# A change to a kernel

A Trainium2 kernel in raw Bass. Each change is traced through the code before it is run; then its result is given, and at the end why.

## The inputs

The reference program's inputs, by name, type and shape:

~~~text
L0_attn_x: float32 [8, 1024, 256]
L0_attn_W_dt: float32 [256, 256]
L0_attn_b_dt: float32 [256]
L0_attn_W_B: float32 [8, 256]
L0_attn_W_C: float32 [8, 256]
L0_attn_A_log: float32 [256, 8]
L0_attn_D_param: float32 [256]
L0_ffn_gate_w: float32 [15, 256]
L0_ffn_fc1_w: float32 [15, 512, 256]
L0_ffn_fc1_b: float32 [15, 512]
L0_ffn_geglu_mult: float32 [15, 256]
L0_ffn_fc2_w: float32 [15, 256, 256]
L0_ffn_fc2_b: float32 [15, 256]
L0_ffn_s_fc1_w: float32 [1024, 256]
L0_ffn_s_fc1_b: float32 [1024]
L0_ffn_s_geglu_mult: float32 [512]
L0_ffn_s_fc2_w: float32 [256, 512]
L0_ffn_s_fc2_b: float32 [256]
~~~

## The kernel

This version passes the check below. Parts that the changes do not touch are left out, as marked.

~~~python
from contextlib import ExitStack
import concourse.bass as bass
from concourse import mybir
F32 = mybir.dt.float32
I32 = mybir.dt.int32
U32 = mybir.dt.uint32
BF16 = mybir.dt.bfloat16
ALU = mybir.AluOpType
ACT = mybir.ActivationFunctionType
AX = mybir.AxisListType
ds = bass.ds
P = 128
# ... lines 13 to 19 left out
SEG = 10
# ... lines 21 to 25 left out
def model_kernel(nc, x, W_dt_t, b_dt, W_bc_t, A_log, D_param, gate_t, fc1_t, fc1_b, mult_t, fc2_t,
                 fc2_b, s_fc1_t, s_fc1_b, s_mult, s_fc2_t, s_fc2_b, out):
    NB, T, D = x.shape
# ... lines 29 to 31 left out
    TOK = NB * T
# ... lines 33 to 40 left out
    GT = 4
    GROUPS = TILES // GT
    def group_rows(t, g):
        return t[ds(g * (GT * P), GT * P), :].rearrange("(p i) d -> p i d", i=GT)
# ... lines 45 to 47 left out
    x_mid = nc.dram_tensor("x_mid", (TOK, D), F32, kind="Internal").ap()
# ... lines 49 to 52 left out
    with ExitStack() as ctx:
        def sb(name, shape, dt=F32):
            return ctx.enter_context(nc.sbuf_tensor(name, shape, dt))
# ... lines 56 to 63 left out
        def wait(eng, signal, count):
            if not isinstance(count, int) or count > 0:
                eng.wait_ge(signal, count)
# ... lines 67 to 87 left out
        def sems(name, n=2):
            return [sem(f"{name}{i}") for i in range(n)]
        bank = ctx.enter_context(nc.psum_tensor("bank", [P, 8, 512], F32))
        arena_x = sb("arena_x", [P, KD * TOK])
        arena_dt = sb("arena_dt", [P, KD * TOK])
        xT = arena_x[:, :].rearrange("p (k t) -> p k t", k=KD)
        dtT = arena_dt[:, :].rearrange("p (k t) -> p k t", k=KD)
        w1 = arena_dt[:, 0:KD * E * 2 * F].rearrange("p (k e f) -> p k (e f)", k=KD, e=E)
        w2 = arena_x[:, 0:KD * E * D].rearrange("p (k e f) -> p k (e f)", k=KD, e=E)
        b1 = arena_x[:, KD * E * D:KD * E * D + E * 2 * F]
# ... lines 98 to 105 left out
        G1 = 10
        group_of = [j * GROUPS // G1 for j in range(G1)]
        group_of += [g for g in range(GROUPS) if g not in group_of]
        def shared_expert(phase_sb, weights, g0, n, to, summed_up=None):
            sh = Memory()
            def sb(name, shape):
                return phase_sb(f"{name}_from{g0}", shape)
            sw1, sb1, sw2, sb2 = weights
            xm = [sb(f"xm{s}", [P, GT, D]) for s in range(2)]
# ... lines 115 to 118 left out
            (xa_turned, xaT_made, gate_done, x_done, gelu_made, glu_made, o_done, bias_in, acc_made) = [sem(name) for name in (
                "xa_turned", "xaT_made", "gate_done", "x_done", "gelu_made", "glu_made", "o_done", "bias_in",
                "acc_made")]
            xa_loaded, xm_loaded, stored = sems("xa_loaded"), sems("xm_loaded"), sems("sh_stored")
            sh.stored = stored
            def load_xa(sp, j, s):
                wait(sp, xa_turned, j - 1)
                sp.dma_start(xa[s][:], group_rows(x_norm, group_of[j + g0])).then_inc(xa_loaded[s], 16)
            def load_xm(sp, j, s):
                if not isinstance(j, int) or j > 1:
                    sp.wait_ge(stored[s], (j - s) * 8)
                sp.dma_start(xm[s][:], group_rows(x_mid, group_of[j + g0])).then_inc(xm_loaded[s], 16)
            def store(sp, j, s):
                if summed_up is None:
                    sp.wait_ge(acc_made, 2 * (j + 1))
                else:
                    summed_up(sp, j)
                sp.dma_start(group_rows(to, group_of[j + g0]), xm[s][:]).then_inc(stored[s], 16)
            def move(sp, j, s):
# ... lines 138 to 141 left out
                load_xm(sp, j, s)
            def move_last(sp):
                for j in (n - 2, n - 1):
                    store(sp, j, j % 2)
                for s in range(2):
                    sp.wait_ge(stored[s], 16 * len(range(s, n, 2)))
            def products(pe, weights_ready):
# ... lines 149 to 170 left out
                def fc2(j, s):
                    pe.wait_ge(glu_made, KS * (j + 1))
                    for p in range(2):
                        wait(pe, acc_made, 2 * (j - 1) + p + 1)
# ... lines 175 to 202 left out
            def glu_part(dve, j, s, i):
# ... lines 204 to 208 left out
                dve.scalar_tensor_tensor(sglu[s][:, i, :], bank[:, 2 * (i % 2) + 1, :], sb1[:, i:i + 1],
                                         sgel[i % 2][:], ALU.add, ALU.mult).then_inc(glu_made, 1)
# ... lines 211 to 213 left out
            def add_out(dve, j, s):
                dve.wait_ge(xm_loaded[s], (j - s) * 8 + 16)
                dve.tensor_tensor(xm[s][:], xm[s][:], sb2[:].unsqueeze(1).to_broadcast([P, GT, D]), ALU.add)\
                   .then_inc(bias_in, 1)
                dve.wait_ge(bias_in, j + 1)
                for p in range(2):
                    dve.wait_ge(o_done, 2 * j + p + 1)
                    dve.tensor_tensor(xm[s][:, 2 * p:2 * p + 2, :], xm[s][:, 2 * p:2 * p + 2, :],
                                      bank[:, 6 + p, :].rearrange("p (i d) -> p i d", i=2), ALU.add)\
                       .then_inc(acc_made, 1)
            sh.load_xm, sh.store, sh.xm, sh.acc_made = load_xm, store, xm, acc_made
# ... lines 225 to 227 left out
        with ExitStack() as part:
            def sb(name, shape, dt=F32):
                return part.enter_context(nc.sbuf_tensor(name, shape, dt))
# ... lines 231 to 237 left out
            def sb(name, shape, dt=F32):
                return weights_part.enter_context(nc.sbuf_tensor(name, shape, dt))
# ... lines 240 to 245 left out
            def sb(name, shape, dt=F32):
                return load_part.enter_context(nc.sbuf_tensor(name, shape, dt))
# ... lines 248 to 251 left out
            stats = [sb(f"stats{s}", [P, GT, 6]) for s in range(2)]
# ... lines 253 to 258 left out
            bc_kept, bc_sent = sem("bc_kept"), sems("bc_sent", 4)
# ... lines 260 to 263 left out
            x_loaded, skip_stored = sems("x_loaded", 4), sems("skip_stored", 4)
# ... lines 265 to 270 left out
            with nc.Block() as block:
                @block.sync
                def _(sp):
                    sp.dma_start(wdt[:], W_dt_t.rearrange("(k p) e -> p k e", p=P)).then_inc(c_loaded, 16)
                    sp.dma_start(wbc[:], W_bc_t.rearrange("(k p) n -> p k n", p=P)).then_inc(c_loaded, 16)
                    sp.dma_start(dbc[:], D_param.partition_broadcast(P)).then_inc(c_loaded, 16)
# ... lines 277 to 279 left out
                    def load(g, c):
                        sp.dma_start(xin[c][:], group_rows(x_rows, g)).then_inc(x_loaded[c], 16)
# ... lines 282 to 286 left out
                    def step(it, c, g):
# ... lines 288 to 290 left out
                        sp.dma_start(group_rows(x_skip, g), xin[c][:]).then_inc(skip_stored[c], 16)
# ... lines 292 to 301 left out
                def _(pool):
# ... lines 303 to 314 left out
                    def rstds(g, s):
# ... lines 316 to 318 left out
                        pool.tensor_scalar(rstd[s][:], meanvar[s][:, :, 1], EPS, None, ALU.add).then_inc(eps_added, 1)
# ... lines 320 to 322 left out
                        pool.tensor_tensor(rstd[s][:], rstd[s][:], minus_half[:].to_broadcast([P, GT]), ALU.pow)\
# ... lines 324 to 327 left out
                    def add_skip(g, c):
                        pool.wait_ge(dx_made, g + 1)
                        pool.tensor_tensor(xin[c][:], xin[c][:], dx[c % 2][:], ALU.add).then_inc(skip_made, 1)
                    def add_log(j, s):
# ... lines 332 to 335 left out
                        pool.tensor_tensor(dt_j, dt_j, mag[s][:], ALU.add).then_inc(sp_made, 1)
# ... lines 337 to 351 left out
                def _(dve):
                    def measure(g, c):
# ... lines 354 to 357 left out
                        for i in range(GT):
                            dve.bn_stats(stats[s][:, i, :], xin[c][:, i, :]).then_inc(stats_made, 1)
# ... lines 360 to 362 left out
                        for i in range(GT):
                            last = dve.bn_aggr(meanvar[s][:, i, :], stats[s][:, i, :])
                        last.then_inc(aggregated, 1)
                    def times_d(g, s):
                        dve.wait_ge(xn_made, g + 1)
                        wait(dve, skip_made, g - 1)
                        dve.tensor_tensor(dx[s][:], xn[s][:], dbc[:].unsqueeze(1).to_broadcast([P, GT, D]), ALU.mult)\
                           .then_inc(dx_made, 1)
                    def positive(j, s):
                        dve.wait_ge(projected, j + 1)
                        settle(dve)
                        for e in range(KD):
                            last = dve.tensor_scalar(dtT[:, e, ds(j * CH, CH)], bank[:, 2 * s + e, :], bdt[:, e:e + 1],
                                                     0.0, ALU.add, ALU.max)
# ... lines 377 to 447 left out
                def _(act):
# ... lines 449 to 456 left out
                    def normalise(g, c):
# ... lines 458 to 462 left out
                        for i in range(GT):
                            last = act.activation(xn[s][:, i, :], xin[c][:, i, :], ACT.Identity, bias=off[s][:, i:i + 1],
# ... lines 465 to 498 left out
            gT = arena_x[:, :].rearrange("p (k b t) -> p k b t", k=KD, b=NB)
            dtT4 = arena_dt[:, :].rearrange("p (k b t) -> p k b t", k=KD, b=NB)
            fast_part = ExitStack()
            def sb(name, shape, dt=F32):
                return fast_part.enter_context(nc.sbuf_tensor(name, shape, dt))
# ... lines 504 to 523 left out
            b_loaded = sems("b_loaded", BUFS)
# ... lines 525 to 529 left out
            acc_loaded, acc_stored = sems("acc_loaded"), sems("acc_stored")
            dt_tanh, dt_made, g_made = sem("dt_tanh"), sem("dt_made"), sem("g_made")
            UNITS = NB * N
            with nc.Block() as block:
                @block.scalar
                def _(act):
# ... lines 536 to 539 left out
                    def make_dt(b):
                        act.wait_ge(dt_tanh, b + 1)
                        act.activation(dtT4[:, :, b, :], dtT4[:, :, b, :], ACT.Identity, bias=dt_mid[:, 0:1],
# ... lines 543 to 555 left out
                    def scale_y(j, q):
                        b, n = j // N, j % N
                        order = ON_ACT.index(q)
                        act.wait_ge(turned, BY_PE * j + q + 1)
                        wait(act, y_summed, BY_ACT * (j - 2) + order + 1)
                        for i, t in enumerate(STEPS[q]):
                            at = (t - 4) * D
                            last = act.activation(scaled[j % 2][:, at:at + D],
# ... lines 564 to 600 left out
                def _(pool):
# ... lines 602 to 604 left out
                    def add_square(j):
                        b, n = j // N, j % N
                        pool.wait_ge(sq_taken, j + 1)
                        if n > 0:
                            wait(pool, sq_made, b * (N - 1) + n - 1)
                            pool.tensor_tensor(sq[b % 2][:], sq[b % 2][:], sq_one[j % 2][:], ALU.add).then_inc(sq_made, 1)
                    times_dt(0, 1)
                    for j in range(UNITS):
                        b, n = j // N, j % N
                        for hf in range(2):
# ... lines 615 to 620 left out
                            pool.tensor_tensor(
                                state[j % STATES][:, :, here], gT[:, :, b, here],
                                b_all[j % BUFS][:, here].unsqueeze(1).to_broadcast([P, KD, TH]), ALU.mult).then_inc(u_made, 1)
# ... lines 624 to 630 left out
                def _(pe):
                    def turn(j, q):
# ... lines 633 to 635 left out
                        elif q == 1:
                            wait(pe, y_added, BY_DVE * j)
                        elif q == 4:
# ... lines 639 to 677 left out
                def _(dve):
# ... lines 679 to 687 left out
                    def scan(j, k):
# ... lines 689 to 691 left out
                        dve.tensor_tensor_scan(h, decay(k), h, 0.0, ALU.mult, ALU.add).then_inc(scanned, 1)
                    def add_y(j, q):
                        b, n = j // N, j % N
                        order = ON_DVE.index(q)
# ... lines 696 to 699 left out
                        for i, t in enumerate(STEPS[q]):
                            last = dve.scalar_tensor_tensor(
                                y_acc[b % 2][:, t, :], bank[:, TURN + (BY_PE * j + q) % 2, i * D:(i + 1) * D],
                                c_tok[:, b * TB + t, n:n + 1], y_acc[b % 2][:, t, :], ALU.mult, ALU.add)
                        last.then_inc(y_added, 1)
                    def take_sum(b):
                        dve.wait_ge(y_summed, BY_ACT * N * (b + 1))
                        flat = y_acc[b % 2][:].rearrange("p t d -> p (t d)")
                        for at, n, which in ((4 * D, 2 * D, SUM), (6 * D, D, SUM_SQ)):
                            dve.tensor_tensor(flat[:, at:at + n], flat[:, at:at + n], bank[:, which, 0:n], ALU.add)\
# ... lines 710 to 731 left out
                def _(sp):
# ... lines 733 to 739 left out
                    def store(b):
                        sp.wait_ge(y_added, (b + 1) * (N * BY_DVE))
                        sp.wait_ge(sum_taken, (b + 1) * BY_ACT)
                        sp.dma_start(rows_of(x_mid, b), halves(y_acc[b % 2])).then_inc(acc_stored[b % 2], 16)
                    def load_b(j):
                        b, n = j // N, j % N
                        wait(sp, u_made, 2 * (j - BUFS + 1))
                        sp.dma_start(b_all[j % BUFS][:], bc_rows[n, b * T:(b + 1) * T].partition_broadcast(P))\
# ... lines 748 to 765 left out
            with nc.If(rescaled > 0):
                nc.all_engine_barrier()
                scan_part = ExitStack()
                def sb(name, shape, dt=F32):
                    return scan_part.enter_context(nc.sbuf_tensor(name, shape, dt))
# ... lines 771 to 782 left out
                z_made, tanh_z, dA_made, scanned = sems("z_made"), sems("tanh_z"), sems("dA_made"), sems("scanned")
# ... lines 784 to 800 left out
                with nc.Block() as block:
# ... lines 802 to 812 left out
                    def _(pool):
                        def body(it, s, seg, L):
                            wait(pool, scanned[s], it)
                            z = rows(dA[s], L)
                            for k in range(KD):
                                last = pool.tensor_tensor(
                                    z[:, k], dtT4[:, k, :, ds(seg * SEG, L)].unsqueeze(1).to_broadcast([P, N, NB, L]),
                                    a_neg[:, k, :].unsqueeze(2).unsqueeze(3).to_broadcast([P, N, NB, L]), ALU.mult)
# ... lines 821 to 860 left out
                    def _(dve):
                        dve.tensor_copy(pick[:], ident[0:2 * N, 0:2 * N].unsqueeze(2).to_broadcast([2 * N, 2 * N, P]))\
# ... lines 863 to 865 left out
                        def body(it, s, seg, L):
                            at = ds(seg * SEG, L)
                            uu, cc = rows(u, L), rows(hc, L)
                            dve.wait_ge(b_spread, seg + 1)
                            for k in range(KD):
                                for half_no in range(2):
                                    n0 = half_no * HN
                                    last = dve.tensor_tensor(
                                        uu[:, k, n0:n0 + HN], gT[:, k, :, at].unsqueeze(1).to_broadcast([P, HN, NB, L]),
# ... lines 875 to 886 left out
                            dve.tensor_tensor(grid(h0), grid(t1), u3[:, :, :, 0], ALU.add).then_inc(h0_made, 1)
# ... lines 888 to 891 left out
                            dve.tensor_reduce(norm2[:], bank[:, 4, 0:W].rearrange("p (r b) -> p b r", r=R), AX.X,
                                              ALU.add).then_inc(norm2_made, 1)
                            dve.wait_ge(norm_made, seg + 1)
                            dve.tensor_scalar(norm[:], norm[:], 1e-8, None, ALU.add).then_inc(eps_in, 1)
# ... lines 896 to 900 left out
                            dve.tensor_tensor(u3[:, :, :, 0], grid(h0), scale[:].unsqueeze(1).to_broadcast([P, R, NB]),
# ... lines 902 to 904 left out
                            dve.tensor_tensor_scan(h[:, 0:W * L], dA[s][:, 0:W * L], u[:, 0:W * L], 0.0, ALU.mult,
                                                   ALU.add).then_inc(scanned[s], 1)
# ... lines 907 to 917 left out
                            for k in range(KD):
                                last = dve.tensor_reduce(gT[:, k, :, at], cc[:, k].rearrange("p n b t -> p b t n"), AX.X,
                                                         ALU.add)
# ... lines 921 to 926 left out
                def sb(name, shape, dt=F32):
                    return turn_part.enter_context(nc.sbuf_tensor(name, shape, dt))
                ycp = sb("ycp", [P, KD, P])
                xs = sb("xs", [P, D])
                x2 = sb("x2", [P, D])
                y_copied, y_turned, xs_loaded, x2_made, x2_stored = (
                    sem("y_copied"), sem("y_turned"), sem("xs_loaded"), sem("x2_made"), sem("x2_stored"))
                with nc.Block() as block:
                    @block.sync
                    def _(sp):
                        def body(i):
# ... lines 938 to 940 left out
                            sp.dma_start(x_mid[ds(i * P, P), :], x2[:]).then_inc(x2_stored, 16)
# ... lines 942 to 959 left out
                    def _(dve):
                        def body(i):
                            dve.wait_ge(xs_loaded, 16 * (i + 1))
                            dve.wait_ge(y_turned, i + 1)
                            wait(dve, x2_stored, 16 * i)
                            dve.tensor_tensor(x2[:], xs[:], bank[:, 0, 0:D], ALU.add).then_inc(x2_made, 1)
                        rounds(dve, TILES, body)
                turn_part.close()
                end_phase()
        with ExitStack() as part:
            def sb(name, shape, dt=F32):
                return part.enter_context(nc.sbuf_tensor(name, shape, dt))
            weight = sb("weight", [P, TILES, TOPK])
            row_i = sb("row_i", [P, TILES, TOPK], I32)
            tile_expert = sb("tile_expert", [1, XT], I32)
            tile_row = sb("tile_row", [P, 2], I32)
            owner = sb("owner", [P, 2])
            b2 = sb("b2", [P, E * D])
            shared_weights = (sb("sw1", [P, KD, 2 * FS]), sb("sb1", [P, 2 * KS]), sb("sw2", [P, KS, D]),
                              sb("sb2", [P, D]))
            sw1, sb1, sw2, sb2 = shared_weights
            route_part = ExitStack()
# ... lines 982 to 988 stand in the diff
            over = arena_x[:, left:left + E * TILES].rearrange("p (e i) -> p e i", e=E)
            all_logits = arena_dt[:, left:left + TILES * (E + 1)].rearrange("p (i e) -> p i e", e=E + 1)
            gate = sb("gate", [P, KD, E])
            xnT = [sb(f"xnT{c}", [P, KD, GN]) for c in range(4)]
            stats = [sb(f"statsb{c}", [P, GT, 6]) for c in range(2)]
            meanvar = [sb(f"meanvarb{c}", [P, GT, 2]) for c in range(4)]
            rstd = [sb(f"rstdb{c}", [P, GT]) for c in range(4)]
            minus_mean = [sb(f"minus_meanb{c}", [P, GT]) for c in range(2)]
            off = [sb(f"offb{c}", [P, GT]) for c in range(4)]
            best = [sb(f"best{c}", [P, GT, 8]) for c in range(2)]
            best_at = [sb(f"best_at{c}", [P, GT, 8], U32) for c in range(2)]
            all_best = sb("all_best", [P, TILES, TOPK])
            best_f = [sb(f"best_f{c}", [P, GT, TOPK]) for c in range(2)]
            spare = late + 6 * GD
            logitT = arena_x[0:E, spare:spare + GN]
            spare += GN
            CHOSEN = GT * TOPK * E
            def chosen_like(at):
                return arena_x[:, at:at + CHOSEN].rearrange("p (i k e) -> p i k e", i=GT, k=TOPK)
# ... lines 1008 to 1010 left out
            earlier = arena_x[:, spare:spare + P]
            spare += P
            taken = [arena_x[:, spare + c * GT * E:spare + (c + 1) * GT * E].rearrange("p (i e) -> p i e", i=GT)
                     for c in range(2)]
            assert spare + 2 * GT * E <= late + E * 2 * F
            seen = [sb(f"seen{c}", [P, GT, E]) for c in range(2)]
            row_f = sb("row_f", [P, GT, E])
            picked = sb("picked", [P, GT, TOPK])
            ek = weight
            z_sum = sb("z_sum", [P, TILES])
            s_sum = z_sum
            first_row = sb("first_row", [P, E])
            ints = sb("ints", [P, TILES * TOPK], I32)
            choice_i = ints[:].rearrange("p (i k) -> p i k", k=TOPK)
            choice_all = sb("choice_all", [P, TILES, TOPK])
            step_f = sb("step_f", [P, TILES])
            two_f = sb("two_f", [P, 2])
            counted = sb("counted", [P, E])
            n_tiles = sb("n_tiles", [P, E])
            tiles_to = sb("tiles_to", [P, E])
            past = sb("past", [P, 2, E])
# ... lines 1032 to 1045 stand in the diff
                "st_made", "ag_made", "ep_made", "mean_turned", "rs_made", "off_made", "xn2_made", "xn2_turned",
                "xnT_made")]
            logits_done, logitT_made, logits_turned, logits_kept, best_made, at_made, index_made = [sem(n) for n in (
                "logits_done", "logitT_made", "logits_turned", "logits_kept", "best_made", "at_made", "index_made")]
            chosen_made, taken_made, seen_made, ranked, rank_read, row_step, rows_made = [sem(n) for n in (
                "chosen_made", "taken_made", "seen_made", "ranked", "rank_read", "row_step", "rows_made")]
            gate_done, x_done, gelu_made, glu_made, o_done, bias_in, acc_made = [sem(n) for n in (
                "gate_done", "x_done", "gelu_made", "glu_made", "o_done", "bias_in", "acc_made")]
            consts_made, earlier_made, pads_made, junk_made, cleared = [sem(n) for n in (
                "consts_made", "earlier_made", "pads_made", "junk_made", "cleared")]
            counts_done, table_step, shift_made, exp_made = [sem(n) for n in (
                "counts_done", "table_step", "shift_made", "exp_made")]
            c_sent = sems("c_sent", 4)
            SLOTS_ALL = G1 * KS
            FIRST, LAST = -4, SLOTS_ALL + 2
            def turn_slot(g):
                return 5 * g // 2 - 3
            def routed_at(q):
                return [g for g in range(GROUPS) if turn_slot(g) == q]
            def last_shared_upto(g):
# ... lines 1066 to 1087 stand in the diff
                    sp.dma_start(sw1[:], s_fc1_t.rearrange("(k p) f -> p k f", p=P)).then_inc(s_loaded, 16)
                    with nc.allow_non_contiguous_dma(reason="small constants, once"):
                        sp.dma_start(sb1[:], s_fc1_b.rearrange("(k p) -> p k", p=P)).then_inc(s_loaded, 16)
                        sp.dma_start(smul[:], s_mult.rearrange("(k p) -> p k", p=P)).then_inc(s_loaded, 16)
                    sp.dma_start(sw2[:], s_fc2_t.rearrange("(k p) f -> p k f", p=P)).then_inc(s_loaded, 16)
# ... lines 1093 to 1114 stand in the diff
                        c = g % 4
                        pool.wait_ge(ag_made, g + 1)
                        wait(pool, xn2_made, g - 3)
                        pool.tensor_scalar(rstd[c][:], meanvar[c][:, :, 1], EPS, None, ALU.add).then_inc(ep_made, 1)
                        pool.wait_ge(ep_made, g + 1)
                        pool.tensor_scalar(minus_mean[c % 2][:], meanvar[c][:, :, 0], -1.0, None, ALU.mult)\
                            .then_inc(mean_turned, 1)
                        pool.tensor_tensor(rstd[c][:], rstd[c][:], minus_half[:].to_broadcast([P, GT]), ALU.pow)\
                            .then_inc(rs_made, 1)
                        pool.wait_ge(mean_turned, g + 1)
                        pool.wait_ge(rs_made, g + 1)
                        pool.tensor_tensor(off[c][:], minus_mean[c % 2][:], rstd[c][:], ALU.mult).then_inc(off_made, 1)
                    def scatter(g):
                        pool.wait_ge(rows_made, g + 1)
                        for t in range(g * GT, (g + 1) * GT):
                            wait(pool, c_sent[t % 4], 48 * (t // 4))
                            for k in range(TOPK):
                                pool.indirect_dma_start(
                                    out=row_table, out_offset=bass.IndirectOffsetOnAxis(ap=row_i[:, t, k:k + 1], axis=0),
# ... lines 1134 to 1164 left out
                def _(pe):
                    def turn(g):
                        pe.wait_ge(xn2_made, g + 1)
                        wait(pe, xnT_made, g)
                        for k in range(KD):
                            for i in range(GT):
                                last = pe.transpose(bank[:, 4 + k, i * P:(i + 1) * P], xn2[g % 2][:, i, k * P:(k + 1) * P],
# ... lines 1172 to 1193 left out
                    def fc1(q):
                        j, i = q // KS, q % KS
                        xT_j = xnT[group_of[j] % 4]
                        pe.wait_ge(xnT_made, group_of[j] + 1)
# ... lines 1198 to 1207 left out
                    def fc2(j, p):
                        pe.wait_ge(glu_made, KS * (j + 1))
                        wait(pe, acc_made, 2 * j + p)
# ... lines 1211 to 1218 left out
                    for q in range(FIRST, LAST):
# ... lines 1220 to 1225 left out
                        for g in routed_at(q - 4):
                            rank(g)
                        j, i = q // KS, q % KS
                        if q == 0:
                            pe.wait_ge(s_loaded, 80)
                            pe.wait_ge(s_scaled, 1)
                        if 0 <= q < SLOTS_ALL:
                            fc1(q)
                        if j >= 1 and i < 2:
                            fc2(j - 1, i)
                        if turn_slot(GROUPS - 1) + 5 == q:
                            pe.wait_ge(rank_read, GROUPS)
                            pe.matmul(bank[:, 7, 64:64 + E], ones[:], seen[0][:, 0, :], start=True, stop=True)\
                              .then_inc(counts_done, 1)
                @block.scalar
                def _(act):
                    w1_rows = fc1_t.rearrange("(k p) e f -> p k (e f)", p=P)
                    w2_rows = fc2_t.rearrange("(k p) e d -> p k (e d)", p=P)
# ... lines 1244 to 1255 stand in the diff
                        act.wait_ge(xn2_turned, g + 1)
                        wait(act, logits_done, g - 3)
                        wait(act, x_done, KS * (last_shared_upto(g - 4) + 1))
                        act.activation(xnT[g % 4][:], bank[:, 4:6, :], ACT.Copy).then_inc(xnT_made, 1)
                    def copy_logits(g):
                        act.wait_ge(logits_done, g + 1)
                        wait(act, logits_turned, g)
                        act.activation(logitT, bank[0:E, 3, :], ACT.Copy).then_inc(logitT_made, 1)
                    def gelu(q):
                        i = q % KS
                        act.wait_ge(gate_done, q + 1)
                        wait(act, glu_made, q)
                        act.activation(sgel[:], bank[:, 2 * (q % 2), :], ACT.Gelu,
                                       bias=sb1[:, KS + i:KS + i + 1]).then_inc(gelu_made, 1)
                    def load_b1(m):
                        at = ds(m * B1P, B1P)
                        act.dma_start(b1[:, at], b1_row[at].partition_broadcast(P)).then_inc(w_loaded, 16)
                    act.preload_act_table_set("gelu_and_others")
                    for q in range(FIRST, LAST):
                        for g in routed_at(q):
                            copy_xnT(g)
                        for g in routed_at(q - 1):
                            copy_logits(g)
                        if q == 0:
                            act.wait_ge(s_loaded, 80)
                            act.dma_start(wmul[:], mult_t.rearrange("(k p) e -> p k e", p=P)).then_inc(w2_loaded, 16)
                        if 0 <= q < SLOTS_ALL:
                            gelu(q)
                        for g in routed_at(q + 1):
                            normalise(g)
# ... lines 1286 to 1301 stand in the diff
                            act.wait_ge(rows_made, GROUPS)
                            load_b1(3)
                    act.preload_act_table_set("exp_and_others")
                    act.wait_ge(shift_made, 2)
                    act.activation(all_logits[:, :, 0:E], all_logits[:, :, 0:E], ACT.Exp).then_inc(exp_made, 1)
                    act.activation(ek[:], ek[:], ACT.Exp).then_inc(exp_made, 1)
                    act.wait_ge(w_loaded, 16 * W_LOADS)
# ... lines 1309 to 1317 stand in the diff
                            last = dve.bn_aggr(meanvar[g % 4][:, i, :], stats[g % 2][:, i, :])
                        last.then_inc(ag_made, 1)
                    def three_best(g):
                        dve.wait_ge(logits_turned, g + 1)
                        here = slice(g * GT, (g + 1) * GT)
                        dve.tensor_copy(all_logits[:, here, 0:E],
                                        bank[:, 3, 0:GT * (E + 1)].rearrange("p (i e) -> p i e", e=E + 1)[:, :, 0:E])\
                           .then_inc(logits_kept, 1)
                        dve.wait_ge(logits_kept, g + 1)
                        for i in range(g * GT, (g + 1) * GT):
                            dve.max(best[g % 2][:, i % GT, :], all_logits[:, i, :]).then_inc(best_made, 1)
                        dve.wait_ge(best_made, GT * (g + 1))
                        for i in range(g * GT, (g + 1) * GT):
                            last = dve.max_index(best_at[g % 2][:, i % GT, :], best[g % 2][:, i % GT, :], all_logits[:, i, :])
                        last.then_inc(at_made, 1)
                    def choose(g):
                        s, here = g % 2, slice(g * GT, (g + 1) * GT)
                        dve.wait_ge(at_made, g + 1)
                        dve.tensor_copy(all_best[:, here, :], best[s][:, :, 0:TOPK])
# ... lines 1337 to 1339 left out
                        dve.tensor_tensor(
                            chosen[s], expert_no[:].unsqueeze(1).unsqueeze(2).to_broadcast([P, GT, TOPK, E]),
                            best_f[s][:].unsqueeze(3).to_broadcast([P, GT, TOPK, E]), ALU.is_equal).then_inc(chosen_made, 1)
                        dve.wait_ge(chosen_made, g + 1)
                        wait(dve, ranked, g)
                        dve.tensor_reduce(taken[s], chosen[s].rearrange("p i k e -> p i e k"), AX.X, ALU.add)\
                           .then_inc(taken_made, 1)
                        dve.wait_ge(taken_made, g + 1)
                        for i in range(GT):
                            wait(dve, seen_made, GT * g + i)
                            onto = seen[s][:, i + 1, :] if i + 1 < GT else seen[1 - s][:, 0, :]
                            dve.tensor_tensor(onto, seen[s][:, i, :], taken[s][:, i, :], ALU.add).then_inc(seen_made, 1)
                    def rows(g):
                        s, here = g % 2, slice(g * GT, (g + 1) * GT)
                        dve.wait_ge(ranked, g + 1)
                        dve.tensor_tensor(row_f[:], bank[:, 7, 0:GT * E].rearrange("p (i e) -> p i e", e=E),
                                          first_row[:].unsqueeze(1).to_broadcast([P, GT, E]), ALU.add).then_inc(rank_read, 1)
                        dve.wait_ge(rank_read, g + 1)
                        dve.tensor_tensor(one_row, chosen[s], row_f[:].unsqueeze(2).to_broadcast([P, GT, TOPK, E]),
                                          ALU.mult).then_inc(row_step, 1)
                        dve.wait_ge(row_step, 2 * g + 1)
                        dve.tensor_reduce(picked[:], one_row, AX.X, ALU.add).then_inc(row_step, 1)
                        dve.wait_ge(row_step, 2 * g + 2)
                        dve.tensor_copy(row_i[:, here, :], picked[:]).then_inc(rows_made, 1)
                    def glu(q):
                        j, i = q // KS, q % KS
                        dve.wait_ge(x_done, q + 1)
                        dve.wait_ge(gelu_made, q + 1)
                        wait(dve, o_done, 2 * (j - 1))
                        if q == KS:
                            dve.wait_ge(cleared, 16)
# ... lines 1371 to 1385 stand in the diff
                        dve.tensor_tensor(rows_k, rows_k, wmul[:, k, e0:e1].unsqueeze(2).to_broadcast([P, e1 - e0, D]),
                                          ALU.mult).then_inc(w_scaled, 1)
                    n = [0]
                    def table(ins):
                        ins.then_inc(table_step, 1)
                        n[0] += 1
                        dve.wait_ge(table_step, n[0])
                    def tile_table():
                        dve.wait_ge(counts_done, 1)
                        table(dve.tensor_copy(counted[:], bank[:, 7, 64:64 + E]))
                        table(dve.tensor_tensor(over, counted[:].unsqueeze(2).to_broadcast([P, E, TILES]),
                                                step_f[:].unsqueeze(1).to_broadcast([P, E, TILES]), ALU.is_gt))
                        table(dve.tensor_reduce(n_tiles[:], over, AX.X, ALU.add))
                        table(dve.tensor_tensor_scan(tiles_to[:], ones[:, 0:E], n_tiles[:], 0.0, ALU.mult, ALU.add))
                        table(dve.tensor_tensor(past[:], two_f[:].unsqueeze(2).to_broadcast([P, 2, E]),
                                                tiles_to[:].unsqueeze(1).to_broadcast([P, 2, E]), ALU.is_ge))
                        table(dve.tensor_reduce(owner[:], past[:], AX.X, ALU.add))
                        table(dve.tensor_tensor(skipped[:], past[:], n_tiles[:].unsqueeze(1).to_broadcast([P, 2, E]), ALU.mult))
                        table(dve.tensor_reduce(tiles_ahead[:], skipped[:], AX.X, ALU.add))
                        table(dve.scalar_tensor_tensor(tile_row_f[:], owner[:], float(TILES), two_f[:], ALU.mult, ALU.add))
# ... lines 1406 to 1414 left out
                    for q in range(FIRST, LAST):
                        if q == 0:
                            dve.wait_ge(s_loaded, 80)
                            dve.tensor_tensor(sw2[:], sw2[:], smul[:].unsqueeze(2).to_broadcast([P, KS, D]), ALU.mult)\
# ... lines 1419 to 1424 left out
                        if q == SLOTS_ALL:
# ... lines 1426 to 1428 left out
                            dve.tensor_tensor(ek[:], all_best[:], all_best[:, :, 0:1].to_broadcast([P, TILES, TOPK]),
                                              ALU.subtract).then_inc(shift_made, 1)
                            dve.tensor_tensor(here, here, all_best[:, :, 0:1].to_broadcast([P, TILES, E]), ALU.subtract)\
# ... lines 1432 to 1442 left out
                        if i == 3 and 0 <= j < G1:
                            add_bias(j)
                        if q in (22, 25, 28, 31):
                            dve.wait_ge(w2_loaded, 16 * (1 + W2N))
                            scale_w2((q - 22) // 3)
                    dve.wait_ge(exp_made, 2)
                    table(dve.tensor_reduce(z_sum[:], all_logits[:, :, 0:E], AX.X, ALU.add))
                    table(dve.reciprocal(z_sum[:], z_sum[:]))
                    table(dve.tensor_tensor(ek[:], ek[:], z_sum[:].unsqueeze(2).to_broadcast([P, TILES, TOPK]), ALU.mult))
                    table(dve.tensor_reduce(s_sum[:], ek[:], AX.X, ALU.add))
                    table(dve.tensor_scalar(s_sum[:], s_sum[:], 1e-20, None, ALU.add))
                    table(dve.reciprocal(s_sum[:], s_sum[:]))
                    table(dve.tensor_tensor(weight[:], ek[:], s_sum[:].unsqueeze(2).to_broadcast([P, TILES, TOPK]), ALU.mult))
# ... lines 1456 to 1458 left out
            def sb(name, shape, dt=F32):
                return exp_part.enter_context(nc.sbuf_tensor(name, shape, dt))
# ... lines 1461 to 1477 left out
            xg_loaded, ye_stored = sems("xg_loaded", NB4), sems("ye_stored", NB4)
# ... lines 1479 to 1481 left out
            with nc.Block() as block:
# ... lines 1483 to 1607 left out
                def _(dve):
# ... lines 1609 to 1622 left out
                    def add_bias(c, j):
# ... lines 1624 to 1627 left out
                        dve.tensor_tensor(hid[s][:], bank[:, 2 + s, :], b1[:, ds(e_no * (2 * F), 2 * F)],
                                          ALU.add).then_inc(hid_made, 1)
# ... lines 1630 to 1635 left out
                    def take_y(c, it, j):
# ... lines 1637 to 1639 left out
                        dve.tensor_tensor(ye[c % NB4][:], bank[:, 6 + c % 2, 0:D], b2[:, ds(e_no * D, D)], ALU.add)\
# ... lines 1641 to 1655 left out
            def sb(name, shape, dt=F32):
                return part.enter_context(nc.sbuf_tensor(name, shape, dt))
            G2 = GROUPS - G1
            assert G1 == 2 * (G2 - 1)
            order = [0, 1, 2]
            for j in range(2, G2 - 1):
                order += [2 * j - 1, G1 + j - 2, 2 * j]
            order += [G1 - 1, G1 + G2 - 3, G1 + G2 - 2, G1 + G2 - 1]
            assert sorted(order) == list(range(GROUPS))
            RING = 4
            Y3, TT = GT * TOPK * D, GT * D
            y3 = [arena_x[:, c * Y3:(c + 1) * Y3].rearrange("p (i d) -> p i d", i=GT) for c in range(RING)]
            total = [arena_dt[:, c * TT:(c + 1) * TT].rearrange("p (i d) -> p i d", i=GT) for c in range(RING)]
            y3_loaded, total_loaded, stored = sems("y3_loaded", RING), sems("total_loaded", RING), sems("stored", RING)
            summed = [sem(f"summed{k}") for k in range(TOPK)]
            def place(g):
                return order.index(g)
            def summed_up(eng, j):
                eng.wait_ge(summed[TOPK - 1], GT * (place(G1 + j) + 1))
            sh = shared_expert(sb, shared_weights, G1, G2, out_rows, summed_up)
            with nc.Block() as block:
                @block.sync
                def _(sp):
                    def load(q):
                        g, c = order[q], q % RING
                        wait(sp, summed[TOPK - 1], GT * (q - RING + 1))
                        choices = choice_out[ds(group_of[g] * CH * SLOTS, CH * SLOTS), :]
                        sp.dma_start(y3[c], choices.rearrange("(p i k) d -> p i (k d)", i=GT, k=SLOTS)[:, :, 0:TOPK * D])\
                          .then_inc(y3_loaded[c], 16)
                        if g < G1:
                            wait(sp, stored[g % RING], 16 * (g // RING))
                            sp.dma_start(total[g % RING], group_rows(x_mid, group_of[g])).then_inc(total_loaded[g % RING], 16)
                    def store(g):
                        sp.wait_ge(summed[TOPK - 1], GT * (place(g) + 1))
                        sp.dma_start(group_rows(out_rows, group_of[g]), total[g % RING]).then_inc(stored[g % RING], 16)
                    for q in range(GROUPS):
                        if q >= RING and order[q - RING] < G1:
                            store(order[q - RING])
                        load(q)
                    for q in range(GROUPS - RING, GROUPS):
                        if order[q] < G1:
                            store(order[q])
                    for c in range(RING):
                        sp.wait_ge(stored[c], 16 * len(range(c, G1, RING)))
                @block.gpsimd
                def _(pool):
                    for j in range(2):
                        sh.load_xm(pool, j, j)
                    for j in range(2, G2):
                        sh.store(pool, j - 2, j % 2)
                        sh.load_xm(pool, j, j % 2)
# ... lines 1707 to 1724 left out
                def _(dve):
                    def add_choices(places):
                        for u in places:
                            if u % GT == 0:
# ... lines 1729 to 1731 left out
                                if g < G1:
                                    dve.wait_ge(total_loaded[g % RING], 16 * (g // RING + 1))
                                else:
                                    dve.wait_ge(sh.acc_made, 2 * (g - G1 + 1))
                        for k in range(TOPK):
                            if k:
                                dve.wait_ge(summed[k - 1], places[-1] + 1)
                            for u in places:
                                q, i = u // GT, u % GT
                                g = order[q]
                                onto = total[g % RING] if g < G1 else sh.xm[(g - G1) % 2][:]
                                dve.scalar_tensor_tensor(
                                    onto[:, i, :], y3[q % RING][:, i, k * D:(k + 1) * D],
                                    weight[:, group_of[g] * GT + i, k:k + 1], onto[:, i, :], ALU.mult, ALU.add)\
# ... lines 1746 to 1801 left out
~~~

## The check

Each version is built for the chip and then run in the instruction-level simulator with its race detector on. The run must end, and the outputs must be finite and agree with the reference within bounds. A version can fail by a data race, a semaphore race, a deadlock, NaN or inf, wrong values, a read of memory that it has not written, or a refusal by the build. The simulator fills memory that was never written with NaN and refuses most reads of bytes that still belong to an earlier tile.

## Change 1, to the kernel above

~~~diff
--- before.py
+++ after.py
@@ -982,7 +982,8 @@
             def sb(name, shape, dt=F32):
                 return route_part.enter_context(nc.sbuf_tensor(name, shape, dt))
             late, GD = KD * E * D, GT * D
-            x2 = [arena_x[:, late + c * GD:late + (c + 1) * GD].rearrange("p (i d) -> p i d", i=GT) for c in range(4)]
+            in_arena = [arena_x[:, late + c * GD:late + (c + 1) * GD].rearrange("p (i d) -> p i d", i=GT) for c in range(4)]
+            in_b2 = [b2[:, c * GD:(c + 1) * GD].rearrange("p (i d) -> p i d", i=GT) for c in range(3)]
             xn2 = [arena_x[:, late + (4 + c) * GD:late + (5 + c) * GD].rearrange("p (i d) -> p i d", i=GT)
                    for c in range(2)]
             left = KD * E * 2 * F
@@ -1032,14 +1033,17 @@
             skipped = sb("skipped", [P, 2, E])
             tiles_ahead = sb("tiles_ahead", [P, 2])
             tile_row_f = sb("tile_row_f", [P, 2])
-            xm = [sb(f"xm{c}", [P, GT, D]) for c in range(2)]
+            x2_own = [sb(f"x2_own{c}", [P, GT, D])[:] for c in range(2)]
+            x2 = [in_arena[2], in_b2[0], in_arena[3], x2_own[0], in_b2[1], x2_own[1], in_b2[2], in_arena[0], in_arena[1]]
             sgel = sb("sgel", [P, GN])
             sglu = [sb(f"sglu{c}", [P, KS, GN]) for c in range(2)]
             smul = sb("smul", [P, KS])
             wmul = sb("wmul", [P, KD, E])
             RPP = (E + 1) * TILES // P
             junk = sglu[1][:].rearrange("p k t -> p (k t)")[:, 0:RPP * P]
-            x2_loaded, xn2_stored, xm_loaded, stored = sems("x2_loaded", 4), sems("xn2_stored"), sems("xm_loaded"), sems("sh_stored")
+            NX = len(x2)
+            assert all(g not in group_of[:G1] for g in range(GROUPS - NX, GROUPS) if g % NX in (1, 4, 6))
+            x2_loaded, xn2_stored, stored = sems("x2_loaded", NX), sems("xn2_stored"), sems("sh_stored", G1)
             gate_loaded, s_loaded, w2_loaded, w_loaded, s_scaled, w_scaled = [sem(n) for n in (
                 "gate_loaded", "s_loaded", "w2_loaded", "w_loaded", "s_scaled", "w_scaled")]
             st_made, ag_made, ep_made, mean_turned, rs_made, off_made, xn2_made, xn2_turned, xnT_made = [sem(n) for n in (
@@ -1066,22 +1070,24 @@
                 return max([j for j in range(G1) if group_of[j] <= g], default=-1)
             W1N, W2N = 8, 4
             W1P, W2P, B1P = E * 2 * F // W1N, E * D // W2N, E * 2 * F // 4
-            W_LOADS = W1N + W2N + 4
+            W_LOADS = W1N + 1 + 4
             EH = (E + 1) // 2
             with nc.Block() as block:
                 @block.sync
                 def _(sp):
                     def load_x2(g):
-                        sp.dma_start(x2[g % 4], group_rows(x_mid, g)).then_inc(x2_loaded[g % 4], 16)
+                        if g - NX in group_of[:G1]:
+                            sp.wait_ge(stored[group_of.index(g - NX)], 16)
+                        elif g >= NX:
+                            sp.wait_ge(xn2_made, g - NX + 1)
+                        sp.dma_start(x2[g % NX], group_rows(x_mid, g)).then_inc(x2_loaded[g % NX], 16)
                     def store_xn2(g):
                         sp.wait_ge(xn2_made, g + 1)
                         sp.dma_start(group_rows(x_norm, g), xn2[g % 2]).then_inc(xn2_stored[g % 2], 16)
-                    def load_xm(j):
-                        wait(sp, stored[j % 2], 16 * (j // 2))
-                        sp.dma_start(xm[j % 2][:], group_rows(x_mid, group_of[j])).then_inc(xm_loaded[j % 2], 16)
-                    def store_xm(j):
+                    def store_sum(j):
                         sp.wait_ge(acc_made, 2 * (j + 1))
-                        sp.dma_start(group_rows(x_mid, group_of[j]), xm[j % 2][:]).then_inc(stored[j % 2], 16)
+                        g = group_of[j]
+                        sp.dma_start(group_rows(x_mid, g), x2[g % NX]).then_inc(stored[j], 16)
                     for g in range(4):
                         load_x2(g)
                     sp.dma_start(gate[:], gate_t.rearrange("(k p) e -> p k e", p=P)).then_inc(gate_loaded, 16)
@@ -1093,22 +1099,21 @@
                     sp.dma_start(sb2[:], s_fc2_b.partition_broadcast(P)).then_inc(s_loaded, 16)
                     sp.wait_ge(junk_made, 1)
                     sp.dma_start(row_table.rearrange("(p r) o -> p (r o)", p=P), junk).then_inc(cleared, 16)
-                    load_xm(0)
-                    load_xm(1)
+                    load_x2(4)
+                    load_x2(5)
                     for q in range(FIRST, LAST):
                         for g in routed_at(q):
                             store_xn2(g)
-                            if g + 4 < GROUPS:
+                            if 6 <= g + 4 < GROUPS:
                                 load_x2(g + 4)
                         j, i = q // KS, q % KS
                         if i == 2 and 1 <= j < G1:
-                            store_xm(j - 1)
-                        if i == 0 and 2 <= j < G1:
-                            load_xm(j)
-                    store_xm(G1 - 1)
+                            store_sum(j - 1)
+                    store_sum(G1 - 1)
                     for s in range(2):
                         sp.wait_ge(xn2_stored[s], 8 * GROUPS)
-                        sp.wait_ge(stored[s], 8 * G1)
+                    for j in range(G1):
+                        sp.wait_ge(stored[j], 16)
                 @block.gpsimd
                 def _(pool):
                     def rstds(g):
@@ -1244,12 +1249,12 @@
                     b1_row, b2_row = fc1_b.rearrange("e f -> (e f)"), fc2_b.rearrange("e d -> (e d)")
                     def normalise(g):
                         c = g % 4
-                        act.wait_ge(x2_loaded[c], 16 * (g // 4 + 1))
+                        act.wait_ge(x2_loaded[g % NX], 16 * (g // NX + 1))
                         act.wait_ge(off_made, g + 1)
                         wait(act, xn2_turned, g - 1)
                         wait(act, xn2_stored[g % 2], 16 * (g // 2))
                         for i in range(GT):
-                            last = act.activation(xn2[g % 2][:, i, :], x2[c][:, i, :], ACT.Identity,
+                            last = act.activation(xn2[g % 2][:, i, :], x2[g % NX][:, i, :], ACT.Identity,
                                                   bias=off[c][:, i:i + 1], scale=rstd[c][:, i:i + 1])
                         last.then_inc(xn2_made, 1)
                     def copy_xnT(g):
@@ -1286,16 +1291,21 @@
                         if q % 2 == 1 and 0 < q < 2 * W2N:
                             at = ds(q // 2 * W2P, W2P)
                             act.dma_start(w2[:, :, at], w2_rows[:, :, at]).then_inc(w2_loaded, 16)
-                            act.dma_start(b2[:, at], b2_row[at].partition_broadcast(P)).then_inc(w_loaded, 16)
                         if q % 2 == 1 and 2 * W2N < q < 2 * W2N + 2 * W1N:
                             at = ds((q // 2 - W2N) * W1P, W1P)
                             act.dma_start(w1[:, :, at], w1_rows[:, :, at]).then_inc(w_loaded, 16)
                         if q == turn_slot(GROUPS - 1) + 2:
                             for s in range(2):
                                 act.wait_ge(xn2_stored[s], 8 * GROUPS)
+                            act.wait_ge(xn2_made, GROUPS)
+                            act.dma_start(b2[:], b2_row.partition_broadcast(P)).then_inc(w_loaded, 16)
+                            act.wait_ge(stored[group_of.index(8)], 16)
                             load_b1(0)
+                            load_b1(2)
+                        if q == turn_slot(GROUPS - 1) + 4:
+                            act.wait_ge(stored[group_of.index(9)], 16)
+                            act.wait_ge(stored[group_of.index(11)], 16)
                             load_b1(1)
-                            load_b1(2)
                         if q == turn_slot(GROUPS - 1) + 5:
                             act.wait_ge(logits_turned, GROUPS)
                             act.wait_ge(ranked, GROUPS)
@@ -1309,9 +1319,9 @@
                 @block.vector
                 def _(dve):
                     def measure(g):
-                        dve.wait_ge(x2_loaded[g % 4], 16 * (g // 4 + 1))
+                        dve.wait_ge(x2_loaded[g % NX], 16 * (g // NX + 1))
                         for i in range(GT):
-                            dve.bn_stats(stats[g % 2][:, i, :], x2[g % 4][:, i, :]).then_inc(st_made, 1)
+                            dve.bn_stats(stats[g % 2][:, i, :], x2[g % NX][:, i, :]).then_inc(st_made, 1)
                         dve.wait_ge(st_made, GT * (g + 1))
                         wait(dve, off_made, g - 3)
                         for i in range(GT):
@@ -1371,15 +1381,16 @@
                         dve.scalar_tensor_tensor(sglu[j % 2][:, i, :], bank[:, 1, :], sb1[:, i:i + 1], sgel[:],
                                                  ALU.add, ALU.mult).then_inc(glu_made, 1)
                     def add_bias(j):
-                        s = j % 2
-                        dve.wait_ge(xm_loaded[s], 16 * (j // 2 + 1))
-                        dve.tensor_tensor(xm[s][:], xm[s][:], sb2[:].unsqueeze(1).to_broadcast([P, GT, D]), ALU.add)\
+                        g = group_of[j]
+                        dve.wait_ge(xn2_made, g + 1)
+                        dve.tensor_tensor(x2[g % NX], x2[g % NX], sb2[:].unsqueeze(1).to_broadcast([P, GT, D]), ALU.add)\
                            .then_inc(bias_in, 1)
                     def add_out(j, p):
+                        half_of = x2[group_of[j] % NX][:, 2 * p:2 * p + 2, :]
                         dve.wait_ge(bias_in, j + 1)
                         dve.wait_ge(o_done, 2 * j + p + 1)
-                        dve.tensor_tensor(xm[j % 2][:, 2 * p:2 * p + 2, :], xm[j % 2][:, 2 * p:2 * p + 2, :],
-                                          bank[:, 6, :].rearrange("p (i d) -> p i d", i=2), ALU.add).then_inc(acc_made, 1)
+                        dve.tensor_tensor(half_of, half_of, bank[:, 6, :].rearrange("p (i d) -> p i d", i=2), ALU.add)\
+                           .then_inc(acc_made, 1)
                     def scale_w2(m):
                         k, e0, e1 = m // 2, (0, EH)[m % 2], (EH, E)[m % 2]
                         rows_k = w2[:, k, :].rearrange("p (e d) -> p e d", e=E)[:, e0:e1, :]
~~~

### Trace

1. Hunks in order.
   - `x2` as four arena slots becomes `in_arena` (4) plus `in_b2` (3 slots inside `b2`).
   - `xm` gives way to two `x2_own` buffers. `x2` is now a list of 9, `NX` = 9, with an assert. `x2_loaded` has 9 semaphores, `stored` has `G1`, and `xm_loaded` is gone.
   - `W_LOADS` becomes 8+1+4.
   - SP: `load_x2` gains waits, `load_xm` and `store_xm` go, `store_sum` stores the x2 slot, and the final waits change.
   - ACT: `normalise` uses `g % NX`. The four `b2` loads become one late load, and the `b1` pieces are reordered around `stored` waits.
   - DVE: `measure`, `add_bias` and `add_out` use the x2 slots.

2. Constants. `assert G1 == 2 * (G2 - 1)` with G1 = 10 gives G2 = 6 and GROUPS = 16, so TILES = 64 and TOK = 8192. `bank[:, 6, :]` split as i=2 gives D = 256. `bank[:, 4:6, :]` copied to `[P, KD, GN]` gives KD = 2. GD is 1024 and the arenas hold 16384 floats per partition. `i == 3` and the probe slots fit KS = 4. `group_of[:10]` = 0,1,3,4,6,8,9,11,12,14.

3. Slot map: g%9 = 0 is arena slot 2, 1 is b2 slot 0, 2 is arena slot 3, 3 is own0, 4 is b2 slot 1, 5 is own1, 6 is b2 slot 2, 7 is arena slot 0, 8 is arena slot 1. The last users are therefore: arena 0 by group 7, arena 1 by group 8, arena 2 by group 9, arena 3 by group 11, and the b2 slots by groups 10, 13 and 15. The assert tests 10, 13 and 15 against the shared list; none is in it.

4. Can `load_x2` wait for a store that SP issues later? SP loads g+4 at slot `turn_slot(g)`.
   - Load 9 at q=9 needs `stored[0]`, issued at q=6.
   - Load 10 at q=12 needs `stored[1]`, issued at q=10.
   - Load 12 at q=17 needs `stored[2]`, issued at q=14.
   - Load 13 at q=19 needs `stored[3]`, issued at q=18.
   - Load 15 at q=24 needs `stored[4]`, issued at q=22.
   - Loads 11 and 14 use `xn2_made` 3 and 6.
   
   All are in program order behind their stores, so no cycle appears here. Loads 4 and 5 are issued before the loop, and `6 <= g + 4` prevents a second issue.

5. Does the slot's normalised read precede the bias write? `add_bias` has `dve.wait_ge(xn2_made, g + 1)`; ACT's normalise of g is the reader, and its `x2_loaded` wait covers arrival. For j=0 (g=0) at q=3, for j=5 (g=8) at q=23 and for j=9 (g=14) at q=39, the counts are already reachable. `measure(g)` comes before `off_made`, which precedes normalise. Ordered.

6. Semaphore counts. `x2_loaded[g % 9]` reaches 16*(g//9+1), and the second load of a slot is issued only after the first use is over. `stored[j]` gets a single 16. `w_loaded` receives 8 w1 pieces, 1 b2 and 4 b1, which is 13 = `W_LOADS`. Space: two `xm` buffers are replaced by two of equal size, so it is unchanged.

7. b2 load at q = 34+2 = 36: it waits `xn2_made` ≥ 16. Groups 10, 13 and 15 are not shared in this phase, so normalise is their last reader. Groups 1, 4 and 6 were stored before the loads of 10, 13 and 15 went out. Closed by `act.wait_ge(xn2_made, GROUPS)`. Size: the slots need 3072 floats of E*D.

8. b1 pieces. `b1` starts at KD*E*D, which equals `late`. Piece m covers `late + m*B1P`, with B1P = E*2F/4 = E*F/2. What is E*F? `all_logits` sits in `arena_dt` from `left = KD*E*2*F` = 4*E*F and needs 64*(E+1) more floats within 16384. So E*F ≤ 4096 − 16*(E+1), strictly below 4096. With E = 15 and F = 256, which fits exactly (15360+1024), E*F = 3840 and B1P = 1920.
   - Piece 0: 0..1920, arena slots 0 and 1.
   - Piece 1: 1920..3840, slots 1, 2 and 3.
   - Piece 2: 3840..5760, slot 3 (which spans 3072..4096), then xn2 slots 0 and 1.
   - Piece 3: 5760..7680, xn2 slot 1 and the scratch after it.

9. Piece 2 begins at E*F < 4096 for any legal E and F, so it overwrites the tail of arena slot 3 (256 floats with these values). Its last tenant is group 11, j=7 in `group_of`. That slot is read by `store_sum(7)`, issued by SP at j=8, i=2, q=34, and the read is finished only when `stored[7]` reaches 16.

10. What precedes `load_b1(2)` on ACT at q=36? The waits are `xn2_stored[s]` ≥ 128, `xn2_made` ≥ 16 and `stored[group_of.index(8)]`, which is `stored[5]`. The wait on `stored[group_of.index(11)]` comes only at q=38, before `load_b1(1)`.

11. Could another chain order it? `xn2_stored` completes with group 15's store, which SP issues at q=34 ahead of `store_sum(7)`. `gelu(36)` waits `gate_done` 37 and `glu_made` 36; these can order DVE's adds of j=7 but not the DMA that reads the slot afterwards. No `load_x2` waits on `stored[7]`: those waits use indices 0 to 4. The remaining waiters are ACT at q=38 and SP's tail. The Trainium skill's DMA page says that DMAs are not ordered by queue and that only the full completion increment gives order; these two even come from different issuers. So the read by the SP store and the write by `load_b1(2)` are unordered on the same bytes. The overlapping DMA could also send bias values into `x_mid` for group 11.

12. Remaining places. Piece 0 is covered by `xn2_made` for group 7 and `stored[5]` for group 8. Piece 1 waits 9 and 11, with 8 already waited on. Piece 3 follows the `xn2_stored`, `logits_turned`, `ranked` and `rows_made` waits. `add_out` keeps one PSUM input and one SBUF input, which is legal. The exact DVE slots of `add_out` are left out, but the finding does not need them.

13. Weighing: the lifetimes of the ring, the counts and the deadlock questions close. One fault remains: `load_b1(2)` was moved ahead of the wait on group 11's store although its first columns lie in arena slot 3. The missing order exists on every schedule, so the race detector is expected to report it before any value comparison.

Verdict before the run: it fails with a data race (chance of passing: 5 in 100).

### Result

The version failed with a data race.

~~~text
RaceCondition: Single-core race (core 0)
WRITE(arena_x) without proper synchronization with prior op READ(arena_x) that updates sh_stored7_of4 to 16, but this WRITE only waited on sh_stored7_of4 >= 0 since its last clear or decrement (80 increments before that are not counted). Both are SDMA packets (numbered per (queue, engine) ring, over the whole run, in the order their producers registered them): prior is packets on HWDGE queue of SP (qSPDynamicHW) engines 0,1,2,3,4,5,6,7,8,9,10,11,12,13,14,15 (#179 on engine 0); current is packets on HWDGE queue of Activation (qActDynamicHW) engines 0,1,2,3,4,5,6,7,8,9,10,11,12,13,14,15 (#15 on  [cut]
Prior Instruction I-7587 :  SP DMACopy wait:S[acc_made_of4]>=16 out=[dt.float32@x_mid_set+1441792:[[1024, 128], [1, 1024]]] in=[dt.float32@arena_x_set+10752:[[16384, 128], [1, 1024]]] queue=qSPDynamicHW mode=Copy oob_is_err=True cce_op=AluOpType.bypass single_packet=False ant_dge_precooked=True  update:S[sh_stored7_of4]+=16
Current Instruction I-9628 : ACT DMACopy out=[dt.float32@arena_x_set+11520:[[16384, 128], [1, 1920]]] in=[dt.float32@in_fc1_b_set+3840:[[0, 128], [1, 1920]]] queue=qActDynamicHW mode=Copy oob_is_err=True cce_op=AluOpType.bypass single_packet=False ant_dge_precooked=True  update:S[w_loaded_of4]+=16
~~~

## Trying a fix

Steps 9 to 11 already found this. The prior read, of 1024 floats at 10752, is store_sum(7) raising sh_stored7; the current write, of 1920 at 11520, is load_b1(2). They share 11520 to 11776. The repair must put that load behind `stored[group_of.index(11)]`, which ACT awaits at slot 38.

~~~diff
--- before.py
+++ after.py
@@ -1302,9 +1302,9 @@
                             act.wait_ge(stored[group_of.index(8)], 16)
                             load_b1(0)
-                            load_b1(2)
                         if q == turn_slot(GROUPS - 1) + 4:
                             act.wait_ge(stored[group_of.index(9)], 16)
                             act.wait_ge(stored[group_of.index(11)], 16)
                             load_b1(1)
+                            load_b1(2)
                         if q == turn_slot(GROUPS - 1) + 5:
                             act.wait_ge(logits_turned, GROUPS)
~~~

Piece 2 now follows the full completion of group 11's store, and the slot 36 waits on both `xn2_stored` semaphores still precede it. `copy_xnT(15)` has already waited for the transposes of xn2. Pieces 0, 1 and 3 keep sufficient waits. `w_loaded` still gets 13 increments of 16, no wait is added, and `w_loaded` is awaited only by ACT's last wait, so no new cycle arises. What remains is a second fault hidden behind this one, perhaps in left-out lines, which seems unlikely. Chance of passing: 90 in 100.

The patched version passed the check.

The run confirms the repair in the simulator; the patched version was not run on a chip. The patch cures the fault and keeps the nine-slot ring. It gives up issuing `load_b1(2)` at slot 36, and that piece now also follows group 9's store, whose slot it does not touch. The printed waits of the other `b1` pieces and of the `b2` load show no further place to mend.

## Why change 1 failed

The Trainium skill's DMA page gives the full completion increment as the order an author can rely on between two DMAs. Inside one ring a later packet's write does come after an earlier packet's read, but the store's read runs on the rings of SP's queue and the write of `load_b1(2)` on the rings of ACT's queue. A wait behind `stored[7]` reaching 16 would have ordered them, and ACT had none before that load. In the unchanged kernel the group sums lived in `xm`, outside the arena. The last reader of an `x2` slot there was the normalise, which the `xn2_stored` waits before the loads covered. A chip is exposed too: bias values could reach group 11's rows of `x_mid`. How often that would happen was not measured.

The trace in hindsight. The forecast was right, and by the reported cause. Steps 8 to 11 decided it, and they hold: the range of piece 2, the tenant of arena slot 3, the wait placed too late and the absence of another chain. The message confirms the sizes that step 8 took as fitting. Step 12 left the exact slots of `add_out` open because those lines are left out. The pass of the patched version settles, for the checker only, that the remaining piece, ring and count orders hold. The trace named no second fault, and none showed.

To carry over. When working buffers move into a region that later loads fill in pieces, compute each piece's byte range against each buffer's. Before each load, require that it is ordered behind the completion of the last use of every buffer it touches. This includes a buffer that it overlaps only by a tail.
